# A change to a kernel

A Trainium2 kernel in raw Bass. Each change is traced through the code before it is run; then its result is given, and at the end why.

## The inputs

From the reference program:

~~~python
kernel_name = 'mk_gnn_resnorm_d2_gnn_r16_fe69d6'
_drawn_inputs = setup_inputs
def setup_inputs(seed: int=0):
    np.random.seed(seed)
    _w = jnp.asarray
    def _rec_inputs():
        import jax
        import jax.numpy as jnp
        _gk = jax.random.key(seed)
        x = -0.0004402 + 1 * jax.random.normal(jax.random.fold_in(_gk, 1), (6250, 16), jnp.float32)
        src = jax.random.randint(jax.random.fold_in(_gk, 2), (200000,), 0, 6250, jnp.int32)
        dst = jax.random.randint(jax.random.fold_in(_gk, 3), (200000,), 0, 6250, jnp.int32)
        _o = jnp.argsort(dst, stable=True)
        src = src[_o]
        dst = dst[_o]
        edge_attr_16 = -3.57403e-05 + 0.999761 * jax.random.normal(jax.random.fold_in(_gk, 12), (200000, 16), jnp.float32)
        return (x, src, dst, edge_attr_16)
    x, src, dst, edge_attr_16 = _rec_inputs()
    def _L0_gnn_setup():
        import jax, jax.numpy as jnp
        import numpy as np
        N_NODES = 1875
        N_EDGES = 18750
        IN_FEATS = 16
        OUT_FEATS = 16
        EDGE_DIM = 16
        key = jax.random.key(seed)
        ks = jax.random.split(key, 8)
        feat = jax.random.normal(ks[0], (N_NODES, IN_FEATS), dtype=jnp.float32)
        efeat = jax.random.normal(ks[1], (N_EDGES, EDGE_DIM), dtype=jnp.float32)
        W_msg = jax.random.normal(ks[2], (EDGE_DIM, IN_FEATS * OUT_FEATS), dtype=jnp.float32) * 0.1
        b_msg = jnp.zeros((IN_FEATS * OUT_FEATS,), dtype=jnp.float32)
        W_attn = jax.random.normal(ks[3], (EDGE_DIM, IN_FEATS * OUT_FEATS), dtype=jnp.float32) * 0.1
        b_attn = jnp.zeros((IN_FEATS * OUT_FEATS,), dtype=jnp.float32)
        src = jax.random.randint(ks[4], (N_EDGES,), 0, N_NODES, dtype=jnp.int32)
        dst = jax.random.randint(ks[5], (N_EDGES,), 0, N_NODES, dtype=jnp.int32)
        return {'feat': feat, 'efeat': efeat, 'W_msg': W_msg, 'b_msg': b_msg, 'W_attn': W_attn, 'b_attn': b_attn, 'src': src, 'dst': dst}
    _L0_gnn_all = _L0_gnn_setup()
    _L0_gnn_in = {k: v for k, v in _L0_gnn_all.items() if k in ('W_msg', 'b_msg', 'W_attn', 'b_attn')}
    del _L0_gnn_all
    def _L1_gnn_setup():
        import jax, jax.numpy as jnp
        import numpy as np
        N_NODES = 6250
        N_EDGES = 200000
        D_FEAT = 16
        key = jax.random.key(seed)
        k1, k2, k3 = jax.random.split(key, 3)
        x = jax.random.normal(k1, (N_NODES, D_FEAT), dtype=jnp.float32)
        edge_index = jax.random.randint(k2, (2, N_EDGES), 0, N_NODES, dtype=jnp.int64)
        edge_attr = jax.random.normal(k3, (N_EDGES, D_FEAT), dtype=jnp.float32)
        return {'x': x, 'edge_index': edge_index, 'edge_attr': edge_attr}
    _L1_gnn_all = _L1_gnn_setup()
    _L1_gnn_in = {k: v for k, v in _L1_gnn_all.items() if k in ()}
    del _L1_gnn_all
    return {'x': x, 'src': src, 'dst': dst, 'edge_attr_16': edge_attr_16, 'L0_gnn_W_msg': _L0_gnn_in['W_msg'], 'L0_gnn_b_msg': _L0_gnn_in['b_msg'], 'L0_gnn_W_attn': _L0_gnn_in['W_attn'], 'L0_gnn_b_attn': _L0_gnn_in['b_attn']}
def setup_inputs(seed=0):
    import zlib
    import numpy as np
    out = dict(_drawn_inputs(seed))
    spreads = {'L0_gnn_b_msg': (0.0, 0.1), 'L0_gnn_b_attn': (0.0, 0.1)}
    factors = {}
    for name, (base, spread) in spreads.items():
        noise = np.random.default_rng([zlib.crc32(name.encode()), seed]).standard_normal(out[name].shape)
        drawn = base * np.exp(spread * noise) if base else spread * noise
        out[name] = jnp.asarray(drawn.astype(out[name].dtype))
    for name, factor in factors.items():
        out[name] = (out[name] * factor).astype(out[name].dtype)
    return out
~~~

## The kernel

This version passes the check below. Parts that the changes do not touch are left out, as marked.

~~~python
import concourse.bass as bass
from concourse import mybir
from contextlib import ExitStack
import math
N = 6250
E = 200000
L = 8
NC = 49
NP = 128 * NC
EB = 512
NB = 391
EC = 1563
# ... lines 13 to 25 left out
BIG = -1.0e35
NONE = 100000.0
PADS = -1.0e25
LOW = -3.0e38
WIDE = 880.0
NQE = 4
def plan(upto):
    done, t = [-5, -1], 0
    while len(done) < NQ:
        if upto(t + 1) >= min(CH * (len(done) + 1), EC):
            done.append(t)
        else:
            t += 1
    cover = [max(q for q in range(NQ) if done[q] + 5 <= t) for t in range(RC)]
    return upto, {t: q for q, t in enumerate(done)}, cover
FULL = plan(lambda t: min(EC, 64 + 8 * t))
RCAPS = [56, 45, 43, 41, 40, 40, 39, 38, 38, 37, 37, 36, 36, 35, 35, 35, 34, 34, 34, 33, 33, 33, 32, 32, 32, 32, 31, 31, 31,
         30, 30, 30, 30, 29, 29, 29, 28, 28, 28, 27, 27, 26, 26, 25, 25, 24, 23, 22]
RANKS = [1, 2, 3, 4, 5, 0] + list(range(6, NC - 1))
CAPS = [38] + [RCAPS[x] for x in RANKS]
CAND = 8
# ... lines 47 to 53 stand in the diff
NBT = NB + 5
FAKE = 32 * (NP - N)
HALF = [0] + [12 + math.ceil(5.5 * math.sqrt(32 * c)) for c in range(1, NC + 1)]
WLO = max(h - 32 * c for c, h in enumerate(HALF))
CUTC = [1, CAND + 1, 28, NC + 1]
RUNLO = [WLO + 32 * c - HALF[c] for c in CUTC[0:3]]
RUNHI = [WLO + 32 * (c - 1) + HALF[c - 1] for c in CUTC[1:4]]
PART = [sum(c >= x for x in CUTC[1:3]) for c in range(NC + 1)]
BY_ACT = [c for c in range(1, NC + 1) if c % 5 in (2, 4)]
BY_DVE = [c for c in range(1, NC + 1) if c not in BY_ACT]
def sizes(d):
    return min((s for s in ([8] * e + [6] * f for e in range(9) for f in range(4)) if sum(s) == d), key=len)
GRP, FIRST, LAST = [], [], []
for k in range(NC):
    FIRST.append(len(GRP))
    for a, n in enumerate(sizes(DEG[k])):
        GRP.append((k, sum(sizes(DEG[k])[:a]), n, a))
    LAST.append(len(GRP) - 1)
NGR = len(GRP)
PAIR, FROM = [], []
for g in range(NGR):
    FROM.append(len(PAIR))
    PAIR += [(g, 2 * x) for x in range(GRP[g][2] // 2)]
FROM.append(len(PAIR))
RING = 64
AT, OLD, at, held = [], [], 0, []
for g in range(NGR):
    n = GRP[g][2]
# ... lines 82 to 85 left out
    AT.append(at)
    OLD.append(max(over) if over else None)
    at += n
STEPS, MADE, USED, p, c = [], {}, {}, 0, 0
while c < NGR:
    i = len(STEPS)
    cons = c if MADE.get(LAST[GRP[c][0]], i) < i else None
    spare = cons is not None and p < NGR and i % 12 == 6 and c + 1 < NGR and p > LAST[GRP[c + 1][0]]
    prod = p if not spare and p < NGR and (OLD[p] is None or USED.get(OLD[p], i) <= i - 2) else None
    STEPS.append((prod, cons))
    if prod is not None:
        MADE[p] = i
        p += 1
    if cons is not None:
        USED[c] = i
        c += 1
CUTS = [(0, 16), (16, 32), (32, RK1)]
FR = 80
FAT, at = [], 0
for g in range(NGR):
    if at + GRP[g][2] > FR:
        at = 0
    FAT.append(at)
    at += GRP[g][2]
PLACE, PREV = {}, []
# ... lines 111 to 116 stand in the diff
ADDS = [c for p, c in STEPS[-8:] if p is None]
def KEPT(n):
    return (n + 1) // 2
def gnn_kernel(nc, xt, dst, src, ea, eat, es, wc, cst, cst2, out):
    f32, bf16, i32 = mybir.dt.float32, mybir.dt.bfloat16, mybir.dt.int32
    ALU, ACT, AX = mybir.AluOpType, mybir.ActivationFunctionType, mybir.AxisListType
    RECD = nc.dram_tensor("rec_d", [EP, RW], i32, kind="Internal").ap()
    RTD = nc.dram_tensor("rt_d", [NR, 4], f32, kind="Internal").ap()
    NIDD = nc.dram_tensor("nid_d", [NR + 2], f32, kind="Internal").ap()
    E0D = nc.dram_tensor("e0_d", [NR], f32, kind="Internal").ap()
    CND = nc.dram_tensor("cn_d", [NR], f32, kind="Internal").ap()
    MKD = nc.dram_tensor("mk_d", [RC, MW], f32, kind="Internal").ap()
    FLD = nc.dram_tensor("fl_d", [2, RC], f32, kind="Internal").ap()
    FLGD = nc.dram_tensor("flg_d", [RC, L * 128], bf16, kind="Internal").ap()
    YD = nc.dram_tensor("y_d", [NP, 32], f32, kind="Internal").ap()
    DTD = nc.dram_tensor("dt_d", [ZROW + 1, DW], f32, kind="Internal").ap()
    ctx = ExitStack()
    with ctx:
        def sb(name, shape, dt=f32):
            return ctx.enter_context(nc.sbuf_tensor(name, shape, dt))
        def sem(name):
            return ctx.enter_context(nc.semaphore(name))
        AR = sb("AR", [128, ARENA])
# ... lines 140 to 198 left out
        CS = sb("CS", [128, 884])
# ... lines 200 to 297 left out
        XE = reg([128, 17 * sum(xtop)], i32)
# ... lines 299 to 308 left out
        OUTR = reg([128, NC, 32])
# ... lines 310 to 316 left out
        spare = XP[:, max(DEG[MAIN - 1:]):roff[1], :].rearrange("p j k -> p (j k)").bitcast(f32)
# ... lines 318 to 320 left out
        STS = spare[:, 19 * NC:19 * NC + 3 * REST].rearrange("p (x c) -> p x c", c=REST)
        SSI = spare[:, 19 * NC:19 * NC + 3 * REST].bitcast(i32).rearrange("p (x c) -> p x c", c=REST)
        YS = CS[:, 128:128 + 16 * REST].rearrange("p (c w) -> p c w", w=16)
        SQS = YN[:, 0:REST, 0:16]
# ... lines 325 to 329 left out
        RCL = sb("RCL", [128, REST])
# ... lines 331 to 343 left out
        names = """d_cs d_f d_w d_w2 d_sr d_i0 d_ini d_sc0 d_rl d_s1 d_tl d_mkd d_out d_xn d_fl d_fg d_lr d_fx
            v_hm v_ev v_x1 v_x3 v_tot v_id v_hist v_perm v_tab v_low v_M v_sa v_ln v_p v_pc v_q v_blk v_q0 v_e0 v_c a_c d_b0 d_wr d_c2 v_srch v_rr v_tr v_rb v_w v_gi
# ... lines 346 to 348 left out
            g_m g_b d_sc d_x a_sq p_sq p_c p_v v_nrm a_x a_p a_out d_y d_yl d_yz v_xm d_xg v_ys d_ou v_ad""".split()
        S = {n: sem(n) for n in names}
# ... lines 351 to 361 left out
        d_h0 = [sem(f"d_h0_{a}") for a in range(LAST[0] + 1)]
        d_hl = [sem(f"d_hl{a}") for a in range(LAST[NC - 1] - FIRST[NC - 1] + 1)]
# ... lines 364 to 377 left out
        def hg_sem(g):
            k, j0, n, a = GRP[g]
            return d_h0[a] if k == 0 else d_hl[a] if k == NC - 1 else d_h[g % 4]
        def hg_count(g):
            k, j0, n, a = GRP[g]
            if k in (0, NC - 1):
                return 16 * min(n, CAPS[k] - j0)
            return 16 * sum(min(GRP[h][2], CAPS[GRP[h][0]] - GRP[h][1]) for h in range(FIRST[1], g + 1) if h % 4 == g % 4)
        def em(g, lo=0, hi=None):
            hi = GRP[g][2] if hi is None else hi
            return EMR[:, 512 * (AT[g] + lo):512 * (AT[g] + hi)]
        def feat(g, lo=0, hi=None):
            k, j0, n, a = GRP[g]
            hi = n if hi is None else hi
            return HGF[:, 16 * (FAT[g] + lo):16 * (FAT[g] + hi)]
# ... lines 393 to 399 left out
        def twice(x):
            return x.unsqueeze(2).broadcast_to([128, x.shape[1], 2, 16])
        block = ctx.enter_context(nc.Block())
        @block.sync
        def _(sp):
# ... lines 405 to 417 left out
            sp.dma_start(YD.rearrange("(p c) w -> p c w", c=NC), OUTR[:, :, :]).then_inc(S["d_yz"], 16)
# ... lines 419 to 423 left out
            for k, part in enumerate((0, 0, 0, 1, 1, 2)):
# ... lines 425 to 431 left out
            def regular():
                sp.wait_ge(S["d_y"], 16 * MAIN)
# ... lines 434 to 439 left out
                sp.dma_start(out[127 * NC:N, :].unsqueeze(0), XNN[127:128, 0:N - 127 * NC, :]).then_inc(S["d_out"], 16)
                sp.wait_ge(S["d_out"], 48)
                sp.wait_ge(S["d_ou"], 16 * REST)
            def general():
# ... lines 444 to 475 left out
                def mask(t):
# ... lines 477 to 479 left out
                    sp.dma_start(MK[:, t % 3, :], MKD[t:t + 1, :].broadcast_to([128, MW])).then_inc(d_mk[t % 3], 16)
# ... lines 481 to 491 left out
                def masks(t, nt, pace):
# ... lines 493 to 499 left out
                    if t == 4:
                        sp.wait_ge(S["v_tr"], 12)
                        for h in range(2):
                            for k in range(2):
                                sp.dma_start(FLD[k, 120 * h:120 * h + 120].unsqueeze(1), FLT[:, h, k:k + 1])\
                                  .then_inc(S["d_fl"], 16)
                    if t == 6:
                        sp.wait_ge(S["d_fl"], 64)
                        for h in range(2):
                            for k in range(2):
                                sp.dma_start(FLG2[:, k, h, :], FLD[k:k + 1, :].broadcast_to([128, RC])).then_inc(S["d_fg"], 16)
                    if t == 8:
                        sp.dma_start(tiles[:, NS:RC, :], DI[:, :].unsqueeze(1).broadcast_to([128, RC - NS, DW])).then_inc(S["d_ini"], 16)
# ... lines 513 to 530 left out
                sp.dma_start(out[127 * NC:N, :].unsqueeze(0), Y2[127:128, 0:N - 127 * NC, :]).then_inc(S["d_out"], 16)
# ... lines 532 to 534 left out
        def _(g):
# ... lines 536 to 547 left out
            g.memset(OUTR[:, :, :], 0.0).then_inc(S["g_m"], 1)
# ... lines 549 to 552 left out
            def run_of(x):
                g.indirect_dma_start(WRUN[x][:, :], None, dst.unsqueeze(1), bass.IndirectOffsetOnAxis(ap=RI[:, x:x + 1], axis=0))\
# ... lines 555 to 558 left out
            g.indirect_dma_start(SRC0[:, :], None, src.unsqueeze(1), bass.IndirectOffsetOnAxis(ap=R0[:, 0:1], axis=0)).then_inc(S["d_b0"], 16)
            run_of(2)
            g.wait_ge(S["g_m"], 6)
            def gather(k, h):
                j0, n = GRP[h][1:3]
                if h - 4 >= FIRST[1]:
                    g.wait_ge(hg_sem(h - 4), hg_count(h - 4))
                for j in range(j0, min(j0 + n, CAPS[k])):
                    user = PREV[FROM[h] + (j - j0) // 2]
                    if (j - j0) % 2 == 0 and user >= 0:
                        g.wait_ge(S["v_mult"], user + 1)
                    at = xoff[k % 3] + 17 * j
                    node = SRC0[:, j:j + 1] if k == 0 else XE[:, at:at + 1]
                    g.indirect_dma_start(feat(h, j - j0, j - j0 + 1), None, xt,
                                         bass.IndirectOffsetOnAxis(ap=node, axis=0)).then_inc(hg_sem(h), 16)
            def edges_of(k, start):
                lo = xoff[k % 3]
                g.indirect_dma_start(XE[:, lo:lo + 17 * DEG[k]], None, es,
                                     bass.IndirectOffsetOnAxis(ap=start, axis=0)).then_inc(d_xe[k % 3], 16)
            g.wait_ge(S["d_b0"], 32)
            gather(0, 0)
            edges_of(0, R0[:, 0:1])
            for h in range(1, LAST[0] + 1):
                gather(0, h)
            g.wait_ge(S["v_tab"], 1)
            edges_of(1, E0I[:, 1:2])
            g.wait_ge(d_xe[1], 16)
            gather(1, FIRST[1])
            def regular():
                def runs_of(k):
                    if k >= 3:
                        g.wait_ge(S["v_x1"], k - 2)
                        g.wait_ge(S["v_sa"], k - 2)
                        g.wait_ge(S["a_p"], 4 * (k - 3) + 3)
                        if k == 3:
                            for h in range(LAST[0] + 1):
                                g.wait_ge(hg_sem(h), hg_count(h))
                    edges_of(k, E0I[:, k:k + 1])
# ... lines 597 to 604 stand in the diff
                    g.wait_ge(S["a_out"], k + 1)
                    g.wait_ge(S["v_sa"], k + 1)
                    g.indirect_dma_start(YD, bass.IndirectOffsetOnAxis(ap=NODE[:, k:k + 1], axis=0), OUTR[:, k, :], None)\
                     .then_inc(S["d_y"], 16)
                for k in range(1, NC):
                    feats(k)
                    if 5 <= k < MAIN + 5:
                        results(k - 5)
                for k in range(MAIN, NC):
                    g.indirect_dma_start(YS[:, k - MAIN, :], None, xt, bass.IndirectOffsetOnAxis(ap=NODE[:, k:k + 1], axis=0))\
                     .then_inc(S["d_xg"], 16)
                done = [0]
                def then(i):
                    done[0] += 1
                    i.then_inc(S["g_b"], 1)
                    g.wait_ge(S["g_b"], done[0])
                then(g.memset(MH[:, :], -0.5))
                def norm(lo, hi):
                    y, q = YS[:, lo:hi, :], SQS[:, lo:hi, :]
                    s0, s1, s2 = STS[:, 0, lo:hi], STS[:, 1, lo:hi], STS[:, 2, lo:hi]
                    def row_sums(z):
                        then(g.tensor_tensor(q[:, :, 0:8], z[:, :, 0:8], z[:, :, 8:16], ALU.add))
                        then(g.tensor_tensor(q[:, :, 0:4], q[:, :, 0:4], q[:, :, 4:8], ALU.add))
                        then(g.tensor_tensor(q[:, :, 0:2], q[:, :, 0:2], q[:, :, 2:4], ALU.add))
                        then(g.tensor_tensor(s0, q[:, :, 0], q[:, :, 1], ALU.add))
                    row_sums(y)
                    then(g.tensor_scalar(s0, s0, -1.0 / 16, None, ALU.mult))
                    then(g.tensor_tensor(y, y, s0.unsqueeze(2).broadcast_to([128, hi - lo, 16]), ALU.add))
                    then(g.tensor_tensor(q, y, y, ALU.mult))
                    row_sums(q)
                    then(g.tensor_scalar(s1, s0, 1.0 / 16, 1.0e-5, ALU.mult, ALU.add))
                    then(g.tensor_tensor(s2, s1, MH[:, 0:1].broadcast_to([128, hi - lo]), ALU.pow))
                    then(g.tensor_tensor(y, y, s2.unsqueeze(2).broadcast_to([128, hi - lo, 16]), ALU.mult))
# ... lines 638 to 645 stand in the diff
                        then(g.tensor_tensor(YS[:, lo:hi, :], YS[:, lo:hi, :], OUTR[:, MAIN + lo:MAIN + hi, 0:16], ALU.add))
                        norm(lo, hi)
                        then(g.tensor_tensor(YS[:, lo:hi, :], YS[:, lo:hi, :], means[:, lo:hi, :], ALU.add))
                        norm(lo, hi)
                    else:
                        g.wait_ge(S["v_ys"], 1)
                    if b == 0:
                        g.wait_ge(S["d_out"], 48)
                    for x in range(lo, hi):
                        g.indirect_dma_start(out, bass.IndirectOffsetOnAxis(ap=NODE[:, MAIN + x:MAIN + x + 1], axis=0), YS[:, x, :], None)\
                         .then_inc(S["d_ou"], 16)
            def general():
                for c in range(50):
                    g.wait_ge(S["v_q"], c // 5 + 1)
                    if c >= 8:
                        g.wait_ge(S["v_blk"], c - 7)
                    g.indirect_dma_start(BF[:, c % 8, :], None, dv,
                                         bass.IndirectOffsetOnAxis(ap=QI[:, c:c + 1], axis=0)).then_inc(d_bl[c % 8], 16)
                g.wait_ge(S["v_srch"], 1)
                g.memset(M1[:, :], -1.0).then_inc(S["g_b"], 1)
# ... lines 666 to 693 left out
                g.dma_start(NIDD[0:1].unsqueeze(0), SENT[:, 0:1]).then_inc(S["d_s1"], 16)
                g.dma_start(NIDD[NR + 1:NR + 2].unsqueeze(0), SENT[:, 1:2]).then_inc(S["d_s1"], 16)
# ... lines 696 to 708 left out
                def rows(t, cover):
# ... lines 710 to 712 left out
                    if t >= 4:
                        g.wait_ge(S["p_T"], t - 3)
                        g.wait_ge(S["v_hm"], t - 3)
# ... lines 716 to 738 left out
        def _(a):
# ... lines 740 to 753 left out
            def counts(lo, hi):
                for x in range(lo, hi):
# ... lines 756 to 761 left out
                    a.activation(JKA[:, x % 2, 0:2 * HALF[c]], WRUN[PART[c]][:, at:at + 2 * HALF[c]], ACT.Sign, bias=NB05[:, c:c + 1],
# ... lines 763 to 770 left out
            def regular():
                def evac(g):
                    n = GRP[g][2]
# ... lines 774 to 777 left out
                def sums(k):
                    a.wait_ge(S["p_g"], LAST[k] + 1)
# ... lines 780 to 782 left out
                def result(k):
                    a.wait_ge(S["v_fin"], k + 1)
                    a.activation(OUTR[:, k, 0:16], FT2[:, k % 2, :], ACT.Copy, scale=POS[:, k:k + 1]).then_inc(S["a_out"], 1)
                def weights(g):
                    k, j0, n, x = GRP[g]
                    return em(g).rearrange("p (x a o) -> p x a o", a=2, o=16)[:, :, 0, :], 8 * n, CM[:, 1, k:k + 1]
                def half(w):
                    return EXP[:, 0:16 * w].rearrange("p (x o) -> p x o", o=16)
                def first(k):
                    d = DEG[k]
                    a.wait_ge(S["v_ev"], k + 1)
                    if k >= 2:
                        a.wait_ge(S["p_T"], LAST[k - 2] + 1)
                    a.activation(part(k, 99, 100)[:, 1:d, :], VLD[:, 1:d].unsqueeze(2), ACT.Relu, bias=1.0, scale=-1.0).then_inc(S["a_p"], 1)
# ... lines 797 to 800 left out
                def second(k):
                    a.wait_ge(S["v_x1"], k + 1)
                    if k >= 2:
                        a.wait_ge(S["p_T"], LAST[k - 2] + 1)
                    a.activation(part(k, 0, 96).rearrange("p j (x w) -> p j x w", x=2)[:, :, :, 16:32], twice(upper(RM[:, 0:DEG[k], :])),
                                 ACT.Copy).then_inc(S["a_p"], 1)
                a.wait_ge(S["g_m"], 6)
                first(0)
                second(0)
                evac(0)
                evac(1)
                for i in range(NST + 1):
                    p, c = STEPS[i] if i < len(STEPS) else (None, None)
                    for k in range(1, NC):
                        if p == FIRST[k] - 4:
                            first(k)
                        if p == FIRST[k] - 3:
                            second(k)
                    if i - 2 in FINS:
                        sums(FINS[i - 2])
                    if c is not None:
# ... lines 822 to 830 stand in the diff
                        a.activation(half(w), x[:, 0:w, :], ACT.Exp, bias=shift).then_inc(S["a_x"], 1)
                        a.wait_ge(S["a_x"], 2 * c + 1)
                        a.activation(x, x, ACT.Exp, bias=shift).then_inc(S["a_exp"], 1)
                    if c is not None and c not in ADDS:
                        a.wait_ge(S["a_exp"], c + 1)
                        a.wait_ge(S["v_gm"], 2 * c + 1)
                        a.activation(half(w), x[:, w:2 * w, :], ACT.Copy).then_inc(S["a_x"], 1)
                    if p is not None and p + 2 < NGR:
                        evac(p + 2)
                    if FINS.get(i - 4, NC) < NC - 2:
                        result(FINS[i - 4])
                lo, hi = BATCH[1]
                for x in range(2):
                    a.wait_ge(S["v_var"], x + 1)
                    a.activation(STS[:, 2, lo:hi], STS[:, 1, lo:hi], ACT.Sqrt).then_inc(S["a_z"], 1)
            def general():
                a.wait_ge(S["v_srch"], 1)
                def evac(t):
                    a.wait_ge(S["p_T"], t + 1)
                    if t >= 3:
                        a.wait_ge(S["p_W"], 4 * (t - 3) + 4)
                    a.activation(LT[0:48, t % 3, :], PTB[0:48, :], ACT.Copy).then_inc(S["a_T"], 1)
                def same(t):
                    a.wait_ge(d_mk[t % 3], 16 * (t // 3 + 1))
                    a.activation(UA[:, :], MK[:, t % 3, 0:128], ACT.Abs, bias=NID[:, t:t + 1], scale=-1.0)\
                     .then_inc(S["a_u"], 1)
                    a.wait_ge(S["a_u"], 2 * t + 1)
                    a.activation(U[:, t % 4, :], UA[:, :], ACT.Relu, bias=1.0, scale=-1.0).then_inc(S["a_u"], 1)
                    a.wait_ge(S["a_u"], 2 * t + 2)
                a.wait_ge(S["g_b"], 8)
                def product(t, j):
                    a.wait_ge(S["v_hm"], t + 1)
# ... lines 863 to 873 left out
                def weights(t, nt, pace):
                    if t + 2 < nt:
                        evac(t + 2)
                    if t + 1 < nt:
                        same(t + 1)
                        product(t + 1, 2)
                    if t >= 2:
                        sums(t - 2)
                    if t + 1 < nt:
                        product(t + 1, 3)
                    if t < nt:
                        a.wait_ge(S["v_scan"], 2 * t + 2)
                        a.activation(MC[:, t, :].rearrange("p (h k) -> p h k", k=2),
                                     MT[:, t % 2, :].rearrange("p (h r) -> p h r", r=128)[:, :, 0:128:127], ACT.Copy)\
                         .then_inc(S["a_mc"], 1)
                        v = EM[:, t % 3, :].rearrange("p (x a o) -> p x a o", a=2, o=16)[:, :, 0, :]
                        a.wait_ge(S["v_sub"], 2 * t + 2)
                        a.activation(v, v, ACT.Exp).then_inc(S["a_exp"], 1)
# ... lines 892 to 896 left out
                runs(weights, lambda nt: sums(nt - 1))
                for k in range(4):
                    a.wait_ge(S["v_ex"], k + 1)
                    a.activation(SCR[8 + k], SCR[4 + k], ACT.Exp).then_inc(S["a_ex"], 1)
# ... lines 901 to 903 left out
                for g in range(NG):
# ... lines 905 to 913 left out
                    a.activation(RR, LN, ACT.Exp, scale=-1.0).then_inc(S["a_r"], 1)
# ... lines 915 to 919 left out
        def _(pe):
# ... lines 921 to 954 left out
            def regular():
# ... lines 956 to 959 left out
                def T(g):
                    k, j0, n, a = GRP[g]
# ... lines 962 to 965 left out
                    for j in range(n):
                        i = pe.transpose(PTB[0:K, 128 * j:128 * j + 128], part(k, 0, K)[:, j0 + j, :], IDB[:, :])
# ... lines 968 to 978 left out
                def gsum(g, lo, hi):
                    k, j0, n, a = GRP[g]
# ... lines 981 to 983 left out
                    for j in range(lo, min(hi, n)):
                        if j == 0:
                            if a == 0 and k >= 1:
                                pe.wait_ge(S["a_dn"], k)
                            if g in ADDS:
                                pe.wait_ge(S["a_x"], 2 * g + 1)
# ... lines 990 to 998 left out
                        i = pe.matmul(PDR, IDN, x, start=(a == 0 and j == 0),
                                      stop=(g == LAST[k] and j == n - 1))
# ... lines 1001 to 1006 left out
                for i in range(NST):
                    p, c = STEPS[i] if i < len(STEPS) else (None, None)
                    nx = STEPS[i + 1][0] if i + 1 < len(STEPS) else None
                    old = STEPS[i - 1][1] if 1 <= i <= len(STEPS) else None
                    ahead = [(p, x) for x in range(2, GRP[p][2] // 2)] if p is not None else []
                    ahead += [(nx, 0), (nx, 1)] if nx is not None else []
                    for x in range(4):
# ... lines 1014 to 1017 left out
                        if x == 1 and p is not None and p + 2 < NGR:
                            T(p + 2)
            def general():
# ... lines 1021 to 1028 left out
                for h in range(2):
                    for k, a in enumerate((TN[:, :, 1:129], TE, TC)):
# ... lines 1031 to 1119 left out
        def _(v):
            chain = [0]
            lk = ctx.enter_context(nc.semaphore("v_link"))
            def link(i):
                chain[0] += 1
                i.then_inc(lk, 1)
                v.wait_ge(lk, chain[0])
# ... lines 1127 to 1144 left out
            def counts(part):
                v.wait_ge(d_wr[part], 16)
                for x, c in enumerate(BY_DVE):
# ... lines 1148 to 1156 left out
            v.wait_ge(S["v_c"], sum(c <= CAND for c in BY_DVE))
            v.wait_ge(S["a_c"], sum(c <= CAND for c in BY_ACT))
# ... lines 1159 to 1195 left out
            link(v.tensor_tensor(OH, DGC[:, :].unsqueeze(1).broadcast_to([128, HB, RK1]),
                                 IOTA[:, LOB:LOB + HB].unsqueeze(2).broadcast_to([128, HB, RK1]), ALU.is_equal))
            ohf, cumf = (x.rearrange("p b c -> p (b c)") for x in (OH, CUM))
            link(v.tensor_tensor_scan(cumf, ohf, LASTP[:, 0:1].broadcast_to([128, HB * RK1]), 0.0, ALU.add, ALU.max))
# ... lines 1200 to 1218 left out
            link(v.tensor_tensor(CUM, CUM, BASE.unsqueeze(2).broadcast_to([128, HB, RK1]), ALU.add))
# ... lines 1220 to 1227 left out
            def onehot(c0, c1):
                m = c1 - c0
                v.tensor_tensor(OHQ[:, c0:c1, :], QFR[:, c0:c1].unsqueeze(2).broadcast_to([128, m, 128]),
                                IOTA.unsqueeze(1).broadcast_to([128, m, 128]), ALU.is_equal)
                link(v.tensor_tensor(OHK[:, c0:c1, :], KF[:, c0:c1].unsqueeze(2).broadcast_to([128, m, NC]),
                                     RPOS.unsqueeze(1).broadcast_to([128, m, NC]), ALU.is_equal))
                for x, val in enumerate((PK, FE1)):
                    i = v.tensor_tensor(RH[:, c0:c1, x, :], OHK[:, c0:c1, :],
                                        val[:, c0:c1].unsqueeze(2).broadcast_to([128, m, NC]), ALU.mult)
# ... lines 1237 to 1248 left out
            link(v.tensor_tensor(JK[:, 128:128 + HB], SUF[:, :], CAPB, ALU.is_gt))
            link(v.tensor_reduce(VIO[:, :], JK[:, 128:128 + HB], AX.X, ALU.add))
            v.wait_ge(S["p_v"], 1)
            link(v.tensor_reduce(WV[:, :], PX[0:1, 2, :].rearrange("p (x q) -> p x q", x=4), AX.X, ALU.max))
            link(v.tensor_scalar(WID[:, 1:2], WV[:, 1:2], 1.0, WID[:, 2:3], ALU.max, ALU.mult))
            link(v.scalar_tensor_tensor(WID[:, 3:4], WV[:, 0:1], 1.0, WID[:, 1:2], ALU.add, ALU.mult))
            link(v.scalar_tensor_tensor(VIO[0:1, :], WID[:, 3:4], WIDE, VIO[0:1, :], ALU.is_gt, ALU.add))
            link(v.tensor_tensor(VIO[0:1, :], VIO[0:1, :], WV[:, 2:3], ALU.add))
            v.tensor_tensor(TOT[:, :], VIO[0:1, :], WV[:, 3:4], ALU.add).then_inc(S["v_tot"], 1)
            common = chain[0]
            def regular():
                v.memset(XP[:, :, 96:99], 1.0).then_inc(S["v_xm"], 1)
                v.memset(XP[:, 0:roff[1] + 1:roff[1], 99], 0.0).then_inc(S["v_xm"], 1)
                link(v.tensor_copy(PKI, PDN[:, 0:NC]))
                link(v.tensor_scalar(DGI, PKI, 63, None, ALU.bitwise_and))
                link(v.tensor_copy(DEGR, DGI))
                link(v.tensor_copy(DEGR[:, 0:1], SELD[:, :]))
                link(v.tensor_scalar(NODE, PKI, 6, None, ALU.logical_shift_right))
                link(v.tensor_copy(NODE[:, 0:1], SELN[:, :]))
                v.tensor_scalar(POS, DEGR, 0.0, None, ALU.is_gt)
# ... lines 1269 to 1275 stand in the diff
                    link(v.tensor_scalar(FLR2[:, k % 3, 0:d], VLD[:, 0:d], LOW, 1.0, ALU.mult, ALU.add))
                    v.wait_ge(d_xe[k % 3], 16 * (k // 3 + 1))
                    v.tensor_tensor(edge(k), edge(k), VLD[:, 0:d].unsqueeze(2).broadcast_to([128, d, 16]), ALU.mult)\
                     .then_inc(S["v_ev"], 1)
                def diff(k):
                    v.wait_ge(S["v_ev"], k + 1)
                    if k >= 1:
                        v.wait_ge(S["a_p"], 4 * k)
                    v.tensor_tensor(RM[:, 0:DEG[k], :], edge(k), upper(edge(k)), ALU.subtract).then_inc(S["v_x1"], 1)
                def low(k):
                    v.wait_ge(S["v_x1"], k + 1)
                    if k >= 2:
# ... lines 1288 to 1306 stand in the diff
                    w = PAIRS[s % 2].rearrange("p j (i c) -> p (j i) c", c=32)
                    hb = feat(g, j, j + 2).unsqueeze(2).broadcast_to([128, 32, 32])
                    x = s - FROM[FIRST[k]]
                    v.tensor_tensor_reduce(em(g, j, j + 2).rearrange("p (x c) -> p x c", c=32), w, hb, 1.0, LOW, ALU.mult, ALU.max,
                                           accum_out=MXC[:, k % 2, x:x + 1]).then_inc(S["v_mult"], 1)
                def collapse(k):
                    n = FROM[LAST[k] + 1] - FROM[FIRST[k]]
                    v.wait_ge(S["v_mult"], FROM[LAST[k] + 1])
                    link(v.tensor_reduce(CM[:, 0, k:k + 1], MXC[:, k % 2, 0:n], AX.X, ALU.max))
                    v.tensor_scalar(CM[:, 1, k:k + 1], CM[:, 0, k:k + 1], -1.0, None, ALU.mult).then_inc(S["v_M"], 1)
                def gm(g, h):
                    w = 8 * GRP[g][2]
                    v.wait_ge(S["a_x"], 2 * g + 1 + h)
                    x = em(g).rearrange("p (x a o) -> p x a o", a=2, o=16)[:, w * h:w * h + w, :, :]
                    e = x[:, :, 0, :] if g in ADDS else EXP[:, 0:16 * w].rearrange("p (x o) -> p x o", o=16)
                    v.tensor_tensor(x[:, :, 1, :], x[:, :, 1, :], e, ALU.mult).then_inc(S["v_gm"], 1)
                def pairs(g):
                    half = GRP[g][2] // 2
                    keep = KEPT(half)
                    v.wait_ge(S["a_x"], 2 * g + 2)
                    v.wait_ge(S["v_gm"], 2 * g + 2)
                    sums = em(g, half, 2 * half - keep)
                    v.tensor_tensor(sums, sums, em(g, half + keep, 2 * half), ALU.add).then_inc(S["v_ad"], 1)
                def mean(k):
                    v.wait_ge(S["v_ev"], k + 1)
                    v.tensor_reduce(OUTR[:, k, 16:32], edge(k).rearrange("p j i -> p i j"), AX.X, ALU.add).then_inc(S["v_sa"], 1)
                def weigh(k):
                    v.wait_ge(S["a_dn"], k + 1)
                    if k >= 2:
                        v.wait_ge(S["a_out"], k - 1)
# ... lines 1337 to 1340 left out
                def wide(z):
                    return z.unsqueeze(2).broadcast_to([128, z.shape[1], 16])
# ... lines 1343 to 1352 left out
                def norm(x):
                    if x == 0:
                        link(v.tensor_reduce(STN[:, 0, :], XNN, AX.X, ALU.add))
                    if x == 1:
                        link(v.scalar_tensor_tensor(XNN, wide(STN[:, 0, :]), -1.0 / 16, XNN, ALU.mult, ALU.add))
# ... lines 1358 to 1363 left out
                    if x == 5:
                        return v.tensor_tensor(XNN, XNN, wide(STN[:, 2, :]), ALU.mult)
                def main(x):
                    if x == 0:
                        link(v.tensor_scalar(RCG, DG[:, :], 1.0, None, ALU.max))
                        link(v.reciprocal(RCG, RCG))
                        link(v.tensor_scalar(RCL[:, :], DEGR[:, MAIN:NC], 1.0, None, ALU.max))
                        link(v.reciprocal(RCL[:, :], RCL[:, :]))
                        v.wait_ge(S["d_xn"], 16)
                        v.wait_ge(S["d_yl"], 16)
                        link(v.tensor_tensor(XNN, XNN, YN[:, :, 0:16], ALU.add))
                    if 1 <= x < 6:
                        norm(x - 1)
                    if x == 6:
                        link(norm(5))
                        link(v.tensor_tensor(YN[:, :, 16:32], YN[:, :, 16:32], wide(RCG), ALU.mult))
                    if x == 7:
                        link(v.tensor_tensor(XNN, XNN, YN[:, :, 16:32], ALU.add))
                    if 8 <= x < 13:
                        norm(x - 8)
                    if x == 13:
                        norm(5).then_inc(S["v_ln"], 1)
                def joined(k):
# ... lines 1387 to 1394 stand in the diff
                def centre(lo, hi):
                    y = YS[:, lo:hi, :]
                    link(v.tensor_reduce(STS[:, 0, lo:hi], y, AX.X, ALU.add))
                    link(v.scalar_tensor_tensor(y, wide(STS[:, 0, lo:hi]), -1.0 / 16, y, ALU.mult, ALU.add))
                    link(v.tensor_tensor(SQS[:, lo:hi, :], y, y, ALU.mult))
                def added(lo, hi):
                    link(v.tensor_tensor(YS[:, lo:hi, :], YS[:, lo:hi, :], OUTR[:, MAIN + lo:MAIN + hi, 16:32], ALU.add))
                def last_batch():
                    lo, hi = BATCH[1]
                    st = STS[:, :, lo:hi]
                    for x in range(2):
                        centre(lo, hi)
                        spread(SQS[:, lo:hi, :], st).then_inc(S["v_var"], 1)
                        v.wait_ge(S["a_z"], x + 1)
                        link(v.reciprocal(STS[:, 0, lo:hi], STS[:, 2, lo:hi]))
                        i = v.tensor_tensor(YS[:, lo:hi, :], YS[:, lo:hi, :], wide(STS[:, 0, lo:hi]), ALU.mult)
                        if x == 0:
                            link(i)
                            added(lo, hi)
                    i.then_inc(S["v_ys"], 1)
                valid(0)
# ... lines 1416 to 1422 stand in the diff
                    ahead = [FROM[p] + x for x in range(GRP[p][2] // 2)] if p is not None else []
                    for s in ahead[0:2]:
                        mult(s)
                    if c is not None:
                        gm(c, 0)
                    for s in ahead[2:4]:
                        mult(s)
                    if p is not None and p == LAST[GRP[p][0]]:
                        collapse(GRP[p][0])
                    if c is not None:
                        gm(c, 1)
# ... lines 1434 to 1440 stand in the diff
                                valid(k)
                            if p == FIRST[k] - 5:
                                diff(k)
                            if p == FIRST[k] - 4:
                                low(k)
                            if p == FIRST[k] - 3:
                                mean(k)
                    if i - 3 in FINS:
                        weigh(FINS[i - 3])
                        if FINS[i - 3] >= NC - 2:
                            joined(FINS[i - 3])
                    if 0 <= i - NORMS < 14:
                        main(i - NORMS)
                last_batch()
            def general():
                chain[0] = common
                for b in range(2):
                    v.wait_ge(d_xe[b], 16)
                for h in range(LAST[0] + 1):
                    v.wait_ge(hg_sem(h), hg_count(h))
                v.wait_ge(hg_sem(FIRST[1]), 16 * GRP[FIRST[1]][2])
# ... lines 1462 to 1534 left out
                link(v.tensor_tensor(F5[:, :, :], F4[:, :, :], CY[:, :].unsqueeze(2).broadcast_to([128, 4, RC]), ALU.max))
# ... lines 1536 to 1565 left out
                for h in range(2):
                    v.wait_ge(S["p_t"], 3 * h + 3)
                    b = (PMB, PDN)[h]
                    for k, a in enumerate((NID, E0, CNT)):
                        v.tensor_copy(a[:, 120 * h:120 * h + 120], b[:, 128 * k:128 * k + 120]).then_inc(S["v_tr"], 1)
                v.wait_ge(S["v_tr"], 18)
                link(v.tensor_tensor(INV[:, :, :], IO8.unsqueeze(1).broadcast_to([128, RC, L]),
                                     CNT[:, :].unsqueeze(2).broadcast_to([128, RC, L]), ALU.is_ge))
# ... lines 1574 to 1577 left out
                def feat(t):
                    if t >= 2:
                        v.wait_ge(S["a_m"], 2 * t - 2)
                    v.wait_ge(d_rec[t % 4], 16 * (t // 4 + 1))
                    h = REC[:, t % 4, :].rearrange("p (j w) -> p j w", w=RW)[:, :, 48:64]
                    v.tensor_tensor(HM[:, t % 2, :].rearrange("p (j k) -> p j k", k=16), h,
                                    FLO[:, t, :].unsqueeze(2).broadcast_to([128, L, 16]), ALU.max).then_inc(S["v_hm"], 1)
                def edges(t):
# ... lines 1586 to 1588 left out
                    v.tensor_tensor(EV[:, t % 3, :].rearrange("p (j k) -> p j k", k=16), ef,
                                    VAL[:, t, :].unsqueeze(2).broadcast_to([128, L, 16]), ALU.mult).then_inc(S["v_ev"], 1)
                feat(0)
                edges(0)
                def mult(t, k):
                    v.wait_ge(S["p_W"], 4 * t + k + 1)
                    w = PW[:, 2 * (k % 2):2 * (k % 2) + 2, :].rearrange("p j (i c) -> p (j i) c", c=32)
                    hb = HM[:, t % 2, 32 * k:32 * k + 32].unsqueeze(2).broadcast_to([128, 32, 32])
                    v.tensor_tensor(EM[:, t % 3, 1024 * k:1024 * k + 1024].rearrange("p (x c) -> p x c", c=32), w, hb,
                                    ALU.mult).then_inc(S["v_mult"], 1)
                def sub(t, h):
                    x = EM[:, t % 3, 2048 * h:2048 * h + 2048].rearrange("p (j i a o) -> p j i a o", j=L // 2, a=2, o=16)
                    mb = PMB[:, 256:512].rearrange("p (i o) -> p i o", o=16)
                    v.tensor_tensor(x[:, :, :, 0, :], x[:, :, :, 0, :], mb.unsqueeze(1).broadcast_to([128, L // 2, 16, 16]),
                                    ALU.subtract).then_inc(S["v_sub"], 1)
                def scans(t, nt, pace):
                    b, e = t % 3, t % 2
                    if t < nt:
                        if t >= 3:
                            v.wait_ge(S["p_sum"], t - 2)
                        v.wait_ge(S["v_hm"], t + 1)
# ... lines 1610 to 1612 left out
                    if t < nt:
# ... lines 1614 to 1626 left out
                        if t + 1 < nt:
                            feat(t + 1)
# ... lines 1629 to 1710 left out
                def bc(a):
                    return a.unsqueeze(2).broadcast_to([128, NC, 16])
# ... lines 1713 to 1730 left out
def kernel(**inputs):
# ... lines 1732 to 1759 left out
    cst[:, 820:884] = [128 * sum(c >= d for c in RCAPS) for d in range(BINS)]
# ... lines 1761 to 1774 left out
    for name, a in (("xt", xt), ("dst", dstp), ("src", srcp), ("ea", eap), ("eat", eat), ("es", es), ("wc", wc), ("cst", cst), ("cst2", cst2)):
        a = np.ascontiguousarray(a)
        arrays[f"in_{name}"] = a
        args.append(nc.dram_tensor(f"in_{name}", a.shape, mybir.dt.from_np(a.dtype), kind="ExternalInput").ap())
# ... lines 1779 to 1782 left out
~~~

## The check

Each version is built for the chip and then run in the instruction-level simulator with its race detector on. The run must end, and the outputs must be finite and agree with the reference within bounds. A version can fail by a data race, a semaphore race, a deadlock, NaN or inf, wrong values, a read of memory that it has not written, or a refusal by the build. The simulator fills memory that was never written with NaN and refuses most reads of bytes that still belong to an earlier tile.

## Change 1, to the kernel above

~~~diff
--- before.py
+++ after.py
@@ -47,7 +47,7 @@
 RK1 = NC - 1
 MAIN = NC - 13
 REST = NC - MAIN
-BATCH = [(0, REST - 2), (REST - 2, REST)]
+BATCH = [(0, REST - 4), (REST - 4, REST)]
 DEG = [c + c % 2 for c in CAPS]
 BINS = 64
 LOB, HB = 21, 26
@@ -111,6 +111,14 @@
 for g, j in PAIR:
     PREV.append(PLACE.get(FAT[g] + j, -1))
     PLACE[FAT[g] + j] = FROM[g] + j // 2
+LATE = 34
+SEGS = [[g] for g in range(LAST[0] + 1)]
+for g in range(LAST[0] + 1, NGR):
+    if GRP[g][0] < LATE and g > FIRST[GRP[g][0]] and FAT[g] > FAT[g - 1]:
+        SEGS[-1].append(g)
+    else:
+        SEGS.append([g])
+HMS = [x + 1 for x, seg in enumerate(SEGS) for g in seg]
 FINS = {USED[LAST[k]]: k for k in range(NC)}
 NST = len(STEPS) + 4
 NORMS = [p for p, c in STEPS].index(FIRST[MAIN + 4] + 2)
@@ -597,8 +605,10 @@
                 def feats(k):
                     g.wait_ge(d_xe[k % 3], 16 * (k // 3 + 1))
                     for h in range(FIRST[k] + (k == 1), LAST[k] + 1):
-                        if h == FIRST[k] + 1 and k + 1 < NC:
-                            runs_of(k + 1)
+                        if h == FIRST[k] + 1 and k == 1:
+                            runs_of(2)
+                        if h == FIRST[k] + 1 and k + 2 < NC:
+                            runs_of(k + 2)
                         gather(k, h)
                 g.wait_ge(S["d_yz"], 16)
                 def results(k):
@@ -638,8 +648,8 @@
                 g.wait_ge(S["d_xg"], 16 * REST)
                 g.wait_ge(S["v_sa"], NC)
                 g.wait_ge(S["v_ln"], 1)
-                means = OUTR[:, MAIN:NC - 2, 16:32]
-                then(g.tensor_tensor(means, means, RCL[:, 0:REST - 2].unsqueeze(2).broadcast_to([128, REST - 2, 16]), ALU.mult))
+                means = OUTR[:, MAIN:NC - 4, 16:32]
+                then(g.tensor_tensor(means, means, RCL[:, 0:REST - 4].unsqueeze(2).broadcast_to([128, REST - 4, 16]), ALU.mult))
                 for b, (lo, hi) in enumerate(BATCH):
                     if hi < REST:
                         g.wait_ge(S["a_out"], MAIN + hi)
@@ -822,9 +832,11 @@
                         x, w, shift = weights(c)
                         a.wait_ge(S["v_M"], GRP[c][0] + 1)
                     if c in ADDS:
-                        for h in range(2):
-                            y = x[:, w * h:w * h + w, :]
-                            a.activation(y, y, ACT.Exp, bias=shift).then_inc(S["a_x"], 1)
+                        for q in range(c, NGR) if c == FIRST[NC - 1] else [c] if c < FIRST[NC - 1] else []:
+                            x, w, shift = weights(q)
+                            for h in range(2):
+                                y = x[:, w * h:w * h + w, :]
+                                a.activation(y, y, ACT.Exp, bias=shift).then_inc(S["a_x"], 1)
                     elif c is not None:
                         if c >= 1:
                             a.wait_ge(S["v_gm"], 2 * c)
@@ -1269,7 +1281,7 @@
                 def valid(k):
                     d = DEG[k]
                     if k >= 3:
-                        v.wait_ge(S["v_hm"], LAST[k - 3] + 1)
+                        v.wait_ge(S["v_hm"], HMS[LAST[k - 3]])
                     if k >= 1:
                         v.wait_ge(S["a_p"], 4 * (k - 1) + 1)
                     link(v.tensor_scalar(VLD[:, 0:d], IOTA[:, 0:d], DEGR[:, k:k + 1], None, ALU.is_lt))
@@ -1288,19 +1300,21 @@
                         v.wait_ge(S["p_T"], LAST[k - 2] + 1)
                     x = RM[:, 0:DEG[k], :]
                     v.tensor_tensor(part(k, 32, 48), x, upper(x), ALU.subtract).then_inc(S["v_x3"], 1)
-                def floors(g):
-                    k, j0, n, a = GRP[g]
-                    v.wait_ge(hg_sem(g), hg_count(g))
-                    if g == FIRST[k]:
+                def floors(lo, hi):
+                    k, j0 = GRP[lo][0:2]
+                    for g in range(lo, hi):
+                        v.wait_ge(hg_sem(g), hg_count(g))
+                    if lo == FIRST[k]:
                         v.wait_ge(S["v_ev"], k + 1)
-                    h = feat(g).rearrange("p (j i) -> p j i", i=16)
+                    n = sum(GRP[g][2] for g in range(lo, hi))
+                    h = feat(lo, 0, n).rearrange("p (j i) -> p j i", i=16)
                     v.tensor_tensor(h, h, FLR2[:, k % 3, j0:j0 + n].unsqueeze(2).broadcast_to([128, n, 16]), ALU.max)\
                      .then_inc(S["v_hm"], 1)
                 def mult(s):
                     g, j = PAIR[s]
                     k = GRP[g][0]
                     if j == 0:
-                        v.wait_ge(S["v_hm"], g + 1)
+                        v.wait_ge(S["v_hm"], HMS[g])
                         if OLD[g] is not None:
                             v.wait_ge(S["p_g"], OLD[g] + 1)
                     v.wait_ge(S["p_W"], s + 1)
@@ -1387,8 +1401,11 @@
                     if k == NC - 2:
                         v.wait_ge(S["d_xg"], 16 * REST)
                         v.wait_ge(S["v_sa"], NC)
-                        means = OUTR[:, NC - 2:NC, 16:32]
-                        link(v.tensor_tensor(means, means, wide(RCL[:, REST - 2:REST]), ALU.mult))
+                        means = OUTR[:, NC - 4:NC, 16:32]
+                        link(v.tensor_tensor(means, means, wide(RCL[:, REST - 4:REST]), ALU.mult))
+                        v.wait_ge(S["a_out"], NC - 2)
+                        y = YS[:, REST - 4:REST - 2, :]
+                        link(v.tensor_tensor(y, y, OUTR[:, NC - 4:NC - 2, 0:16], ALU.add))
                     v.wait_ge(S["v_fin"], k + 1)
                     link(v.scalar_tensor_tensor(YS[:, k - MAIN, :], FT2[:, k % 2, :], POS[:, k:k + 1], YS[:, k - MAIN, :],
                                                 ALU.mult, ALU.add))
@@ -1416,7 +1433,7 @@
                 diff(0)
                 low(0)
                 mean(0)
-                floors(0)
+                floors(0, 1)
                 for i in range(NST):
                     p, c = STEPS[i] if i < len(STEPS) else (None, None)
                     nx = STEPS[i + 1][0] if i + 1 < len(STEPS) else None
@@ -1434,7 +1451,13 @@
                         if c in ADDS:
                             pairs(c)
                     if nx is not None:
-                        floors(nx)
+                        k = GRP[nx][0]
+                        if k == 0 or k >= LATE:
+                            floors(nx, nx + 1)
+                        elif nx == FIRST[k]:
+                            for seg in SEGS:
+                                if GRP[seg[0]][0] == k:
+                                    floors(seg[0], seg[-1] + 1)
                     if p is not None:
                         for k in range(1, NC):
                             if p == max(FIRST[k] - 6, 0):
~~~

### Trace

1. Hunks in order.
   - `BATCH` splits 13 leftover columns as (0,9),(9,13) instead of (0,11),(11,13).
   - `SEGS`, `HMS`, `LATE` are new tables that count `v_hm`.
   - `feats` calls `runs_of(k + 2)`: buffer `XE`, semaphores `d_xe`.
   - The gpsimd `means` covers 9 columns of `OUTR` and `RCL`.
   - ACT issues the last column's exponentials together: `em`, `a_x`.
   - `valid`, `floors`, `mult` use the new counts: `HGF`, `FLR2`, `v_hm`.
   - `joined` scales four means and adds two results: `OUTR`, `YS`, `a_out`.
   - The main DVE loop issues a whole column's floors at `nx == FIRST[k]`.

2. Shapes of the batches. NC is 49, MAIN 36, REST 13. gpsimd scales `OUTR[:, 36:45]` by `RCL[:, 0:9]`; DVE scales `OUTR[:, 45:49]` by `RCL[:, 9:13]`. All 13 are covered once. gpsimd waits `a_out` at MAIN + hi = 45, so results 36..44 exist. Columns 45 and 46 land in YS 9 and 10, added in `joined(47)` after `v.wait_ge(S["a_out"], NC - 2)`, which is 47, met by `result(46)`. Columns 47 and 48 keep the FT2 path. Each column receives its result once.

3. Can that wait deadlock? CAPS[47] is 23, DEG 24, three groups. If U is the step using the last group of column 46, ACT runs `result(46)` at U+4, and DVE reaches `joined(47)` at U+6 or later. `v_fin` for 46 comes from `weigh` at U+3. Each engine's earlier work suffices, so no cycle.

4. Exponentials in `ADDS`. Column 48 has DEG 22: groups of 8, 8, 6. At `c == FIRST[48]`, ACT runs q over all three, two `a_x` increments each, in group order. `gm(g, h)` wants `2 * g + 1 + h`, which matches. The wait `v_M` at 49 follows `collapse(48)`, which waits for every `mult` of column 48, so all three `em` blocks are written. Later c of that column give the empty list. The counts close.

5. Segments. Groups join only when `FAT[g] > FAT[g - 1]`, so `feat(lo, 0, n)` is contiguous within 80 slots; a wrap starts a new segment. Columns 0 and 34 onward are singletons, matching the loop's branch `k == 0 or k >= LATE`. Each group is `nx` once, group 0 excepted, which `floors(0, 1)` covers. So the n-th `v_hm` increment is the n-th segment, and `HMS[g]` is right for `mult` and for `valid`.

6. Does hoisting floors deadlock on the feature ring? Floors of column k run when nx is FIRST[k], after every `mult` of column k-1 has been issued by the same step. A gather of column k waits `S["v_mult"], user + 1` for the earlier holder of its slot. The widest column has 56 slots, so with 80 slots no holder belongs to column k itself, even with a wrap of a few slots. Every awaited `mult` is earlier on DVE. No cycle there.

7. Does the earlier `runs_of` deadlock? In `feats(k)` it waits, with argument k+2, for `v_x1` at k, `v_sa` at k, and `a_p` at 4(k-1)+3. Those are `diff`, `mean` and `second` of column k-1, issued at p = FIRST[k-1]-5 and -3, before floors of k-1 or k. At k=1 they are the initial calls. `results(k - 5)` needs a column five back, long consumed. No cycle.

8. Who still reads the bytes that `edges_of(k + 2, ...)` overwrites? It writes `XE` at `xoff[(k + 2) % 3]`, column k-1's buffer. That holds edge attributes, read by DVE and ACT, and the gather indices: `node = ... XE[:, at:at + 1]`. The attribute readers printed are covered by the waits of step 7 (lines 797 to 800 are left out).

9. Are the index-reading gathers of column k-1 complete? The only gather waits on gpsimd are `g.wait_ge(hg_sem(h - 4), hg_count(h - 4))` before gather h. When `runs_of(k + 2)` is reached, only `gather(k, FIRST[k])` has been issued for column k, so completion is known up to FIRST[k]-4. Take k=2: column 1 has DEG 46, six groups, 5..10; column 2 starts at 11. The wait reached is for group 7. Groups 8, 9, 10, all reading `XE` slot 1, may be in flight when `edges_of(4)` writes slot 1. A middle column such as 20 (four groups before it) leaves the same last three unwaited.

10. Does another wait cover them? `v_x1`, `v_sa` and `a_p` come from work on attributes, issued before floors of column k-1. `v_mult` of the slot's earlier holder concerns a holder up to 80 slots back. `v_hm`, the one count that follows those gathers, is not awaited by gpsimd in the printed lines. Before the change, `runs_of(k + 1)` overwrote column k-2's buffer, and every column has at least three groups, so LAST[k-2] is at most FIRST[k]-4: exactly covered. For column 0, which the h-4 rule skips, `if k == 3` waits every `hg_sem(h)`. The change uses up the slack that gave the order.

11. Is queue order enough? The Trainium skill's DMA page says descriptors for gpsimd DMAs are written by Q7 cores, and that two DMAs are ordered only by a completion semaphore. If indices are taken while descriptors are generated, the earlier gather has its indices before the later write is launched; the skill does not say when an indirect DMA's index read ends. So the conflict counts if the index read is held open until the gather completes.

12. Other checks. `d_xe` has no waiter left at its older value, since `v_x1` at k follows `valid(k-1)`. `FLR2[k % 3]` is rewritten after `v_hm` reaches `HMS[LAST[k - 3]]`. New operands are fp32 SBUF on DVE, ACT and gpsimd, all legal.

13. Weighing: deadlock, counts, shapes and values all close. The one access without an ordering wait is `edges_of(k + 2)` over the index columns of the last three gathers of column k-1, first at k=2. The forecast is a data race on `XE`, with real doubt because descriptor generation on one queue may be taken as order.

Verdict before the run: it fails with a data race (chance of passing: 45 in 100).

### Result

The version failed with a data race.

~~~text
RaceCondition: Single-core race (core 0)
WRITE(AR) without proper synchronization with prior op READ(AR) that updates d_h0 to 16, but this WRITE only waited on d_h0 >= 0. The current op is SDMA packets on SWDGE queue 0 (qPoolDynamic) engines 0,1,2,3,4,5,6,7,8,9,10,11,12,13,14,15 (#100 on engine 0).
Prior Instruction I-3003 :  PL DMACopy out=[dt.float32@AR_set+992:[[47824, 128], [1, 16]]] in=[dt.float32@in_xt_set:[[16, 12500], [1, 16]], dt.int32@AR_set+2640:[[47824, 128], [1, 1]], R[Pool_last_index_3001]] queue=qPoolDynamic mode=Copy oob_is_err=True cce_op=AluOpType.bypass single_packet=False ant_dge_precooked=False  update:S[d_h0]+=16
Current Instruction I-3104 :  PL DMACopy out=[dt.int32@AR_set+2232:[[47824, 128], [1, 680]]] in=[dt.int32@in_es_set:[[17, 200768], [1, 17]], dt.int32@E0I_set+4:[[49, 128], [1, 1]], R[Pool_last_index_3102]] queue=qPoolDynamic mode=Copy oob_is_err=True cce_op=AluOpType.bypass single_packet=False ant_dge_precooked=False  update:S[d_xe1]+=16
~~~

## Trying a fix

Step 9 found this. I-3104 is `edges_of(4)` (40 edges, 17 * 40 = 680 words); I-3003 reads index word 2640 = 2232 + 17 * 24, column 1, group 8, whose completion is `d_h0` at 16. `runs_of` must wait for the last three groups of column k-3.

~~~diff
--- before.py
+++ after.py
@@ -599,4 +599,6 @@
                         g.wait_ge(S["v_sa"], k - 2)
                         g.wait_ge(S["a_p"], 4 * (k - 3) + 3)
+                        for h in range(LAST[k - 3] - 2, LAST[k - 3] + 1):
+                            g.wait_ge(hg_sem(h), hg_count(h))
                         if k == 3:
                             for h in range(LAST[0] + 1):
~~~

Earlier groups of column k-3 are already awaited through h - 4, so three more waits close the column. Those gathers are issued by then and no later gather shares their counts, so neither a semaphore race nor a deadlock follows. For column 0 the waits merely repeat. The risk left is a second fault in the hoisted floors, the last-column exponentials or a left-out attribute reader. Chance of passing: 86 in 100.

The patched version passed the check.

The message confirms the trace's buffer and group 8; that groups 9 and 10 were unwaited too follows from the code. The three added waits cure the ordering that the checker demands; the patched version was not run on a chip. The try's "no later gather shares their counts" needs a limit: a gather four groups on does share the `d_h` semaphore, but gpsimd issues it only after the wait, so no semaphore race follows. gpsimd now stops in `runs_of` until column k-3's last gathers complete, which gives up their overlap with issuing `edges_of(k, ...)` and, for the last two groups, column k-2's second group, whose own `h - 4` wait already covers the first of the three. At `k == 3` they come before the kept loop, which still covers column 0 alone. No run tested the other hunks singly.

## Why change 1 failed

The message sets the refill against an index read that nothing orders before it: the read's gather brings `d_h0` to 16, and the write waited on `d_h0 >= 0`. Within one queue of one DMA engine a later packet's write comes after an earlier packet's read, but the message names SDMA packets for the current op alone, and sharing the gpsimd queue did not order the refill after the index read. The gather's completion, awaited directly or through a count that follows it, gives the order. Before the change, the refill came one column later, so the gathers' own `h - 4` waits had already supplied that completion. Harm on a chip is unsettled: the DMA page of the Trainium skill has Q7 cores generate the descriptors on this path.

The trace in hindsight. Steps 8 to 10 decided it, with the right buffer, column and unwaited groups 8, 9, 10.

Step 9 is false in "such as 20 (four groups before it)": column 19 has CAPS 34, split 8, 8, 6, 6, 6, five groups. Its "The only gather waits on gpsimd" also leaves out the `k == 3` loop, which step 10 does cite.

Step 10 is false in "`v_hm`, the one count that follows those gathers": `v_mult` follows them too, through `mult`'s wait on `v_hm`. It is also too broad in "not awaited by gpsimd in the printed lines", since `rows` in gpsimd's `general()` waits on `v_hm`, though not on this path. Its "up to 80 slots back" is too short: column 7's first group sits at slots 72 to 79, and the earlier holder of 76 to 79 is in column 3, two laps back.

Step 11 is too strict in "ordered only by a completion semaphore": within one queue of one engine a later write does follow an earlier read. Its doubt is settled for the checker, to which sharing the gpsimd queue did not order the refill after the index read.

Step 3 took `v_fin` from `weigh`, whose increment is on left-out lines.

Step 7 is false in naming `second`: `diff` awaits `4 * k` counts of `a_p`, so a column makes four. `second` makes the last, and 4(k-1)+3 is reached before it, likely by increments on lines 797 to 800, which step 8 notes are left out.

To carry over. When a prefetch into a rotating buffer is moved earlier, check which completion waits have already covered every DMA that reads that buffer, the index reads of indirect DMAs included, and not only the compute readers.
